# A change to a kernel

A Trainium2 kernel in raw Bass. Each change is traced through the code before it is run; then its result is given, and at the end why.

## The inputs

From the reference program:

~~~python
kernel_name = 'mk_macaron_d1_jaxref_r8_67fd59'
_drawn_inputs = setup_inputs
def setup_inputs(seed: int=0):
    np.random.seed(seed)
    _w = jnp.asarray
    def _L0_attn_setup():
        import jax, jax.numpy as jnp
        import numpy as np
        K_FACTOR = 0.5
        key = jax.random.key(seed)
        k1, k2, k3, k4 = jax.random.split(key, 4)
        B, S, H, I = (1, 256, 512, 1376)
        x = jax.random.normal(k1, (B, S, H), dtype=jnp.float32)
        w_gate = jax.random.normal(k2, (I, H), dtype=jnp.float32) * 0.02
        w_up = jax.random.normal(k3, (I, H), dtype=jnp.float32) * 0.02
        w_down = jax.random.normal(k4, (H, I), dtype=jnp.float32) * 0.02
        return {'x': x, 'w_gate': w_gate, 'w_up': w_up, 'w_down': w_down}
    _L0_attn_in = _L0_attn_setup()
    def _L0_ffn_setup():
        import jax, jax.numpy as jnp
        import numpy as np
        BATCH, SEQ, D = (2, 256, 512)
        K, TOPK, RANK = (64, 16, 16)
        ALPHA = 32.0
        SCALING = ALPHA / RANK
        key = jax.random.key(seed)
        k1, k2, k3, k4 = jax.random.split(key, 4)
        x = jax.random.normal(k1, (BATCH, SEQ, D), dtype=jnp.float32)
        A = jax.random.normal(k2, (K, RANK, D), dtype=jnp.float32) * 0.02
        B = jax.random.normal(k3, (K, D, RANK), dtype=jnp.float32) * 0.02
        Wr = jax.random.normal(k4, (K, D), dtype=jnp.float32) * 0.02
        return {'x': x, 'A': A, 'B': B, 'Wr': Wr}
    _L0_ffn_in = _L0_ffn_setup()
    _d = {'L0_attn_x': _L0_attn_in['x'], 'L0_attn_w_gate': _L0_attn_in['w_gate'], 'L0_attn_w_up': _L0_attn_in['w_up'], 'L0_attn_w_down': _L0_attn_in['w_down'], 'L0_ffn_A': _L0_ffn_in['A'], 'L0_ffn_B': _L0_ffn_in['B'], 'L0_ffn_Wr': _L0_ffn_in['Wr']}
    _x0 = _d['L0_attn_x']
    _d['L0_attn_x'] = jax.random.normal(jax.random.fold_in(jax.random.key(seed), 1), (8, 256, 512), dtype=_x0.dtype)
    del _x0
    return _d
def setup_inputs(seed=0):
    import zlib
    import numpy as np
    out = dict(_drawn_inputs(seed))
    spreads = {}
    factors = {'L0_ffn_A': 2.862, 'L0_ffn_B': 2.707, 'L0_ffn_Wr': 3.135}
    for name, (base, spread) in spreads.items():
        noise = np.random.default_rng([zlib.crc32(name.encode()), seed]).standard_normal(out[name].shape)
        drawn = base * np.exp(spread * noise) if base else spread * noise
        out[name] = jnp.asarray(drawn.astype(out[name].dtype))
    for name, factor in factors.items():
        out[name] = (out[name] * factor).astype(out[name].dtype)
    return out
~~~

## The kernel

This version passes the check below. Parts that the changes do not touch are left out, as marked.

~~~python
from contextlib import ExitStack
import concourse.bass as bass
from concourse import mybir
ALU = mybir.AluOpType
ACT = mybir.ActivationFunctionType
AX = mybir.AxisListType
F32 = mybir.dt.float32
F16 = mybir.dt.float16
BF16 = mybir.dt.bfloat16
I32 = mybir.dt.int32
P = 128
BANK = 512
EPS = 1e-5
TOPK = 16
NEG = -3.0e38
ROUNDS = 7
# ... lines 17 to 19 left out
LEAD = 5
TURNED = 2
# ... lines 22 to 24 left out
        self.name, self.chunks, self.width = name, chunks, width
        self.pieces = []
# ... lines 27 to 35 left out
        self.at, self.bank = at, bank
# ... lines 37 to 41 left out
        self.engine, self.sem, self.count = engine, sem, 0
# ... lines 43 to 46 left out
def build(nc, x, w_r, w_a, w_b, w_g, w_u, w_d, out):
    N, D = x.shape
    KE, KR, I = w_r.shape[1], w_a.shape[1], w_g.shape[1]
    RANK = KR // KE
    NT = N // P
    DC, RC, IC = D // P, KR // P, -(-I // P)
    IPAD = IC * P
# ... lines 54 to 56 left out
    XS = float(2 ** 10)
    GATE_S = 2.0 ** -15
# ... lines 59 to 62 left out
    STAGE = AT_G + IC * D
    MR = Matrix("r", DC, KE, DC, P, 0, 7)
# ... lines 65 to 74 stand in the diff
        calls += [(1, d + LEAD)] if d + LEAD < NT else []
        calls += [(3, d)]
    number = {c: k for k, c in enumerate(calls)}
    with ExitStack() as ctx:
        def sb(name, shape, dt):
            return ctx.enter_context(nc.sbuf_tensor(name, shape, dt))
        def sem(name):
            return ctx.enter_context(nc.semaphore(name))
        ps = ctx.enter_context(nc.psum_tensor("ps", [P, 8 * BANK], F32))
        def bank(b, n=BANK, lo=0):
            return ps[:, b * BANK + lo:b * BANK + lo + n]
        DOWN, COMB, WIDE, EXP, SCORE = 0, 1, 2, 5, 7
        hi = {m.name: sb(f"w_{m.name}_hi", [P, m.chunks, m.width], F16) for m in MATS}
        lo = {m.name: sb(f"w_{m.name}_lo", [P, m.chunks, m.width], F16) for m in MATS}
        mem = sb("mem", [P, STAGE], F32)
# ... lines 90 to 103 left out
        normed = {j: sb(f"normed{j}", [P, D], F32)[:, :] for j in (1, 2)}
        normed[3] = mem[:, at_x + 2 * D:at_x + 3 * D]
# ... lines 106 to 115 left out
        keep = sb("keep", [P, I], F16)
        signs = sb("signs", [P, I], BF16)
        ones = sb("ones", [P, P], BF16)
        scores = sb("scores", [P, KE], F32)
# ... lines 120 to 122 left out
        chosen = sb("chosen", [P, KE], F32)
        weight = sb("weight", [P, KE], F32)
# ... lines 125 to 133 stand in the diff
            cols[name] = cols.get("#", 0)
            cols["#"] = cols[name] + n
            assert cols["#"] <= 64
            return small[:, cols[name]:cols[name] + n]
# ... lines 138 to 142 left out
            for n in ("mag_sum", "thr", "bal", "off", "far", "move"))
        rank2, kth, above, wrong = col("rank2"), col("kth"), col("above"), col("wrong")
# ... lines 145 to 158 stand in the diff
        stored = [sem(f"stored{n}") for n in range(SLOTS)]
        w_loaded = {m.name: [sem(f"w_{m.name}_loaded{n}") for n in range(len(m.pieces))]
# ... lines 161 to 166 stand in the diff
        var_ready = {j: sem(f"var_ready{j}") for j in (1, 2, 3)}
        rstd_half = sem("rstd_half")
        rstd_ready = {j: sem(f"rstd_ready{j}") for j in (1, 2, 3)}
        normed_ready = {j: sem(f"normed_ready{j}") for j in (1, 2, 3)}
        x_hi_ready = {j: sem(f"x_hi_ready{j}") for j in (1, 2, 3)}
        x_lo_ready = {j: sem(f"x_lo_ready{j}") for j in (1, 2, 3)}
        xt_loaded = {j: sem(f"xt_loaded{j}") for j in (1, 2, 3)}
        scored, expert_done, combined = sem("scored"), sem("expert_done"), sem("combined")
        scores_read = sem("scores_read")
        max_ready, exp_ready, routed_ready = sem("max_ready"), sem("exp_ready"), sem("routed_ready")
# ... lines 177 to 180 left out
        up_begun, val_begun = sem("up_begun"), sem("val_begun")
        tanh_ready, gate_ready, mag_ready = sem("tanh_ready"), sem("gate_ready"), sem("mag_ready")
        thr_ready = [sem(f"thr_ready{h}") for h in range(2)]
        counted = [sem(f"counted{h}") for h in range(2)]
# ... lines 185 to 187 left out
        v_hi_ready, v_lo_ready = sem("v_hi_ready"), sem("v_lo_ready")
        vt_hi_loaded, vt_lo_loaded = sem("vt_hi_loaded"), sem("vt_lo_loaded")
        x2_ready = sem("x2_ready")
        dve_chain, pool_chain = sem("dve_chain"), sem("pool_chain")
        def pieces_before(m):
            return sum(len(k.pieces) for k in MATS[:MATS.index(m)])
# ... lines 194 to 211 stand in the diff
        def wait_low(engine, m, piece):
            engine.wait_ge(w_lo_made, pieces_before(m) + piece + 1)
        def slot(t):
            return slots[t % SLOTS]
# ... lines 216 to 220 left out
        def _(sp):
# ... lines 222 to 265 left out
            def turn_p(k):
                turn_p_hi(k)
                turn_p_lo(k)
# ... lines 269 to 276 left out
                sp.wait_ge(v_lo_ready, t + 1)
                sp.dma_start_transpose(vt_lo, v_lo).then_inc(vt_lo_loaded, 16)
# ... lines 279 to 290 stand in the diff
                if d + SLOTS - 1 < NT:
                    load_x(d + SLOTS - 1)
                turn_p(number[3, d])
            load_x(0)
# ... lines 295 to 302 stand in the diff
            turn_x(1, 2)
            load_u(0)
# ... lines 305 to 328 left out
            turn_x(2, 2)
            turn_x(1, LEAD)
# ... lines 331 to 339 stand in the diff
            for d in range(1, FULL):
                tile(d)
            a, b, c, e, f = range(FULL, NT)
            turn_x(2, e)
# ... lines 344 to 368 left out
        def _(pool):
            link = Chain(pool, pool_chain)
# ... lines 371 to 382 stand in the diff
                if t >= 2:
                    pool.wait_ge(flag_ready, t - 1)
# ... lines 385 to 397 left out
            def searches(t, *rounds):
                for n in rounds:
                    search(t, n)
# ... lines 401 to 408 left out
            pool.memset(ones[:, :], 1.0).then_inc(const_made, 1)
            pool.memset(neg_half[:, :], -0.5).then_inc(const_made, 1)
            pool.memset(ident, 0.0).then_inc(const_made, 1)
            for n, damp in enumerate(DAMP):
                link(pool.memset(step_parts[:, n:n + 1], -SPACING / 2 * damp))
            pool.wait_ge(const_made, 3)
# ... lines 415 to 441 stand in the diff
            rstd(2, e)
# ... lines 443 to 458 left out
        def _(pe):
            def three(dst, m, k, cols, x_hi, x_lo, start, stop):
                w_hi, w_lo = hi[m.name][:, k, cols], lo[m.name][:, k, cols]
                pe.matmul(dst, x_hi, w_hi, start=start, stop=False)
                pe.matmul(dst, x_lo, w_hi, start=False, stop=False)
                return pe.matmul(dst, x_hi, w_lo, start=False, stop=stop)
            def norms(m, first=0, end=None):
# ... lines 466 to 475 stand in the diff
                        for b in m.blocks:
                            o, w = b * BANK, min(BANK, m.width - b * BANK)
                            mm = pe.matmul(bank(m.bank, w), ones[0:rows, :],
# ... lines 479 to 482 left out
            def split_done(m, chunk):
                n = m.piece_of(chunk)
                pe.wait_ge(w_hi_made, pieces_before(m) + n + 1)
                wait_low(pe, m, n)
            def busy(n):
                for _ in range(n):
                    pe.matmul(bank(COMB, P), ones[:, :], ones[:, :], start=True, stop=True)
            def turn(t):
                pe.wait_ge(normed_ready[1], t + 1)
                if t:
                    pe.wait_ge(x_lo_ready[1], t)
# ... lines 494 to 499 stand in the diff
                x_hi = [xt_f[k % 2][:, c, :] for c in range(DC)]
                x_lo = [xt_f[k % 2][:, DC + c, :] for c in range(DC)]
                if j == 1 and t < TURNED:
                    pe.wait_ge(x_lo_ready[1], t + 1)
                else:
                    pe.wait_ge(xt_loaded[j], 16 * (t + 1 - (TURNED if j == 1 else 0)))
                if fresh:
                    split_done(MR, 0)
                if k:
                    pe.wait_ge(scores_read, k)
                for c in range(DC):
                    mm = three(bank(SCORE, KE), MR, c, slice(0, KE), x_hi[c], x_lo[c],
                               c == 0, c == DC - 1)
# ... lines 513 to 530 stand in the diff
                            sum_flags(flags_of)
                        for c in range(DC):
                            mm = three(bank(e + o), MA, c, slice(o * BANK, (o + 1) * BANK),
                                       x_hi[c], x_lo[c], c == 0, c == DC - 1)
                mm.then_inc(expert_done, 1)
            def two_turned(dst, m, chunks, x_hi, x_lo, x_lo_loaded, upto, fresh=False):
# ... lines 537 to 542 left out
                for c in range(chunks):
                    mm = pe.matmul(dst, x_lo[:, c, :], hi[m.name][:, c, :], start=False,
                                   stop=c == chunks - 1)
                return mm
# ... lines 547 to 553 stand in the diff
                elif k:
                    pe.wait_ge(added, k)
                two_turned(comb_bank(k), MB, RC, pt_hi[k % 2], pt_lo[k % 2], pt_lo_loaded,
                           16 * (k + 1), fresh).then_inc(combined, 1)
            def wide(m, t, fresh=False, flags_of=None, norms_of=None, begun=None, behind=None):
                xt = xt_2[t % 2]
                for o in range(0, I, BANK):
# ... lines 561 to 567 left out
                    for k in range(DC):
                        if fresh and o == 0:
                            split_done(m, k)
                        mm = three(bank(WIDE + o // BANK, w), m, k, slice(o, o + w),
                                   xt[:, k, :], xt[:, DC + k, :], k == 0, k == DC - 1)
                    if begun is not None and o == BANK:
                        mm.then_inc(begun, 1)
# ... lines 575 to 590 stand in the diff
                    pe.wait_ge(x2_ready, t)
# ... lines 592 to 601 left out
            def tile(d):
# ... lines 603 to 612 stand in the diff
            norms(MR)
# ... lines 614 to 616 left out
            experts(1, 1)
# ... lines 618 to 642 stand in the diff
            for d in range(1, FULL):
# ... lines 644 to 669 left out
        def _(act):
# ... lines 671 to 679 stand in the diff
                                   accum_out=square_sums[0:rows, at:at + 1]).then_inc(squared, 1)
                else:
                    act.activation(squares(m, n).rearrange("p (c w) -> p c w", c=k),
                                   staged(m, c, k, rows), ACT.Square).then_inc(squared, 1)
            def split_hi(m, n):
                c, k, rows = m.pieces[n]
                act.wait_ge(scale_made, MATS.index(m) + 1)
                act.activation(hi[m.name][0:rows, c:c + k, :], staged(m, c, k, rows), ACT.Copy,
                               scale=scale[m.name][0:rows, :]).then_inc(w_hi_made, 1)
# ... lines 689 to 699 left out
            def exps(k):
                act.wait_ge(max_ready, k + 1)
                act.activation(expd[:, :], scores[:, :], ACT.Exp, bias=neg_max, scale=unscale_r
                               ).then_inc(exp_ready, 1)
            def p_to_hi(k):
                act.wait_ge(routed_ready, k + 1)
                if k:
                    act.wait_ge(pt_hi_loaded, 16 * k)
                act.activation(p_hi[:, :], routed[:, :], ACT.Copy).then_inc(p_hi_ready, 1)
            def count(t, n):
                h = t % 2
                act.wait_ge(thr_ready[h], rounds_before(t) + n + 1)
                act.activation(signs[:, :], mags[h], ACT.Sign, bias=thr[h], scale=-1.0,
                               accum_out=bal[h]).then_inc(counted[h], 1)
# ... lines 714 to 719 left out
            def magnitude(t):
                act.wait_ge(gate_ready, t + 1)
                act.activation(mags[t % 2], gate, ACT.Abs, accum_out=mag_sum[t % 2]
                               ).then_inc(mag_ready, 1)
            def v_to_hi(t):
                act.wait_ge(masked_ready, t + 1)
                if t:
                    act.wait_ge(vt_hi_loaded, 16 * t)
                act.activation(v_hi, masked, ACT.Copy).then_inc(v_hi_ready, 1)
            def counts(t, *rounds):
                for n in rounds:
                    count(t, n)
# ... lines 732 to 749 stand in the diff
                count(d + 2, 3)
# ... lines 751 to 758 left out
            for n in range(1, len(MA.pieces)):
                square(MA, n)
# ... lines 761 to 848 stand in the diff
            x_to_hi(2, e)
# ... lines 850 to 891 left out
            p_to_hi(number[3, f])
# ... lines 893 to 922 stand in the diff
                    op0=ALU.mult, op1=ALU.subtract).then_inc(w_lo_made, 1)
            def split_all(m):
                for n in range(len(m.pieces)):
                    split_lo(m, n)
            def norm_stats(j, t):
                if j == 1:
                    dve.wait_ge(x_loaded[t % SLOTS], uses(t))
                elif j == 2:
# ... lines 931 to 943 stand in the diff
                before = t - (TURNED if j == 1 else 0)
                if before:
                    dve.wait_ge(xt_loaded[j], 16 * before)
                dve.tensor_tensor(halves[j][:, D:2 * D], normed[j], halves[j][:, 0:D], ALU.subtract
                                  ).then_inc(x_lo_ready[j], 1)
            def turned_to_lo(t):
                dve.wait_ge(x_hi_ready[1], t + 1)
# ... lines 951 to 959 stand in the diff
                                  ).then_inc(max_ready, 1)
# ... lines 961 to 992 left out
            def add_down(t):
                dve.wait_ge(down_done, t + 1)
                dve.scalar_tensor_tensor(out=slot(t), in0=bank(DOWN), scalar=unscale_m,
                                         in1=slot(t), op0=ALU.mult, op1=ALU.add
                                         ).then_inc(x2_ready, 1)
            def silu(t):
                dve.wait_ge(tanh_ready, t + 1)
                dve.scalar_tensor_tensor(out=gate, in0=gate, scalar=1.0, in1=bank(WIDE, I),
# ... lines 1001 to 1007 stand in the diff
            def gated_ended(t):
                dve.wait_ge(up_done, t + 1)
                dve.scalar_tensor_tensor(out=val[:, 2 * BANK:I], in0=gate[:, 2 * BANK:I], scalar=VAL_S,
                                         in1=bank(WIDE + 2, I - 2 * BANK), op0=ALU.mult, op1=ALU.mult
                                         ).then_inc(val_ready, 1)
# ... lines 1013 to 1039 left out
            def mask(t):
                dve.wait_ge(val_ready, t + 1)
                link(dve.scalar_tensor_tensor(out=masked[:, 0:I], in0=mags[t % 2], scalar=kth, in1=val,
                                              op0=ALU.is_gt, op1=ALU.mult))
# ... lines 1044 to 1085 left out
            def check(t):
# ... lines 1087 to 1092 left out
                dve.memset(spare[:, 4:5], 0.0).then_inc(masked_ready, 1)
            def v_to_lo(t):
# ... lines 1095 to 1097 left out
                dve.tensor_tensor(v_lo, masked, v_hi, ALU.subtract).then_inc(v_lo_ready, 1)
# ... lines 1099 to 1141 stand in the diff
                    x_to_lo(1, d + LEAD + 1)
# ... lines 1143 to 1147 left out
            for j in range(8):
# ... lines 1149 to 1269 stand in the diff
            a, b, c, e, f = range(FULL, NT)
            add_ffn(1, f)
# ... lines 1272 to 1346 left out
def kernel(**inputs):
# ... lines 1348 to 1351 left out
    B, S, D = x.shape
    a, b = inputs["L0_ffn_A"], inputs["L0_ffn_B"]
    K, R, _ = a.shape
# ... lines 1355 to 1370 left out
~~~

## The check

Each version is built for the chip and then run in the instruction-level simulator with its race detector on. The run must end, and the outputs must be finite and agree with the reference within bounds. A version can fail by a data race, a semaphore race, a deadlock, NaN or inf, wrong values, a read of memory that it has not written, or a refusal by the build. The simulator fills memory that was never written with NaN and refuses most reads of bytes that still belong to an earlier tile.

## Change 1, to the kernel above

~~~diff
--- before.py
+++ after.py
@@ -65,10 +65,10 @@
     MA = Matrix("a", DC, KR, 1, P, AT_A, 5)
     MB = Matrix("b", RC, D, 2, P, AT_B, 0)
     MG = Matrix("g", DC, I, 1, P, AT_G, 2)
-    MU = Matrix("u", DC, I, 1, P, 0, 0)
+    MU = Matrix("u", DC, I, 1, P, 0, 2)
     MD = Matrix("d", IC, D, 2, LAST, AT_G, 0)
     MATS = [MR, MA, MB, MG, MU, MD]
-    WHOLE = [MR, MB, MD]
+    WHOLE = [MR, MA, MB, MU, MD]
     dram = {"r": w_r, "a": w_a, "b": w_b, "g": w_g, "u": w_u, "d": w_d}
     calls = [(1, t) for t in range(LEAD)]
     for d in range(NT):
@@ -125,9 +125,9 @@
         flag = sb("flag", [P, 2], BF16)
         small = sb("small", [P, 64], F32)
         ints = sb("ints", [P, 16], I32)
-        stats = {j: sb(f"stats{j}", [P, 6], F32) for j in (1, 2, 3)}
-        mv = {j: sb(f"mv{j}", [P, 2], F32) for j in (1, 2, 3)}
-        rvar = {j: sb(f"rvar{j}", [P, 2], F32) for j in (1, 2, 3)}
+        stats = {j: [sb(f"stats{j}_{h}", [P, 6], F32) for h in range(2)] for j in (1, 2, 3)}
+        mv = {j: [sb(f"mv{j}_{h}", [P, 2], F32) for h in range(2)] for j in (1, 2, 3)}
+        rvar = {j: [sb(f"rvar{j}_{h}", [P, 2], F32) for h in range(2)] for j in (1, 2, 3)}
         neg_half = sb("neg_half", [P, 1], F32)
         cols = {}
         def col(name, n=1):
@@ -145,14 +145,16 @@
         unscale_r, unscale_f, unscale_g, unscale_m = (
             col(n) for n in ("unscale_r", "unscale_f", "unscale_g", "unscale_m"))
         scale = {m.name: col("scale_" + m.name) for m in MATS}
-        half_exp = {m.name: col("half_exp_" + m.name) for m in MATS}
-        norm2 = col("norm2")
+        norm2 = {m.name: col("norm2_" + m.name) for m in MATS}
+        norm_part = {m.name: col("norm_part_" + m.name) for m in MATS}
+        inverse = {n: col("inverse_" + n) for n in ("r", "ab", "g", "gud")}
+        product = col("product")
         spare = sb("spare", [P, 16], F32)
         steps = [sb(f"steps{h}", [P, 8], F32) for h in range(2)]
         step_parts = sb("step_parts", [P, 8], F32)
-        square_sums = sb("square_sums", [P, 16], F32)
+        square_sums = sb("square_sums", [P, 32], F32)
         square_tops = square_sums[:, :].bitcast(BF16)
-        exp_sum, b_off, b_far = spare[:, 0:1], spare[:, 1:2], spare[:, 2:3]
+        b_off, b_far = spare[:, 1:2], spare[:, 2:3]
         greater = spare[:, 8:16]
         flagged = ints[:, 8:9]
         x_loaded = [sem(f"x_loaded{n}") for n in range(SLOTS)]
@@ -161,6 +163,8 @@
                     for m in MATS}
         const_made = sem("const_made")
         squared, norm_summed, scale_made = sem("squared"), sem("norm_summed"), sem("scale_made")
+        a_right_squared, norm_ready, inverse_made = (
+            sem("a_right_squared"), sem("norm_ready"), sem("inverse_made"))
         w_hi_made = sem("w_hi_made")
         w_lo_made = sem("w_lo_made")
         turned = sem("turned")
@@ -194,18 +198,22 @@
         def squares(m, n):
             c, k, rows = m.pieces[n]
             place = {"r": signs[:, :], "a": hi["u"], "b": lo["u"], "g": hi["d"], "u": lo["d"],
-                     "d": mem[:, 2 * IPAD:4 * IPAD]}[m.name]
+                     "d": (signs, keep)[n % 2][:, :]}[m.name]
+            if m is MD:
+                return place.bitcast(BF16)[0:rows, 0:k * m.width]
             if m.name in "abgu":
                 place = place.rearrange("p c w -> p (c w)")
             return place.bitcast(BF16)[0:rows, c * m.width:(c + k) * m.width]
         def banks_of(k):
             return WIDE + 1 if k in (1, 3) else EXP
         def comb_bank(k):
-            return bank(WIDE if k == len(calls) - 2 else COMB)
+            return bank({1: DOWN, len(calls) - 2: WIDE}.get(k, COMB))
         def rounds_before(t):
             return ROUNDS * (t // 2)
         def sum_at(m, n):
             return sum(len(k.pieces) for k in WHOLE[:WHOLE.index(m)]) + n
+        def right_sum_at(n):
+            return sum(len(k.pieces) for k in WHOLE) + n
         def staged(m, c, n, rows):
             a = mem[0:rows, m.at + c * m.width:m.at + (c + n) * m.width]
             return a.rearrange("p (c w) -> p c w", c=n)
@@ -279,12 +287,8 @@
             def tile(d):
                 turn_x(3, d)
                 store(d - 1)
-                if d == 1:
-                    turn_p(number[1, d + LEAD])
-                    turn_v(d + 1)
-                else:
-                    turn_v(d + 1)
-                    turn_p(number[1, d + LEAD])
+                turn_v(d + 1)
+                turn_p(number[1, d + LEAD])
                 turn_x(2, d + 3)
                 if d + LEAD + 1 < NT:
                     turn_x(1, d + LEAD + 1)
@@ -295,8 +299,8 @@
             load_w(MR, 0)
             load_w(MA, 0, 1, 2, 3)
             load_x(1)
+            load_x(2)
             load_w(MB, 0, 1, 2, 3)
-            load_x(2)
             load_x(3)
             load_w(MG, 0, 1, 2, 3)
             load_x(4)
@@ -331,9 +335,9 @@
             turn_v(0)
             load_x(7)
             turn_p(number[1, LEAD])
+            turn_x(2, 3)
             turn_x(3, 0)
             turn_v(1)
-            turn_x(2, 3)
             turn_p(number[3, 0])
             turn_x(1, LEAD + 1)
             load_x(SLOTS - 1)
@@ -371,12 +375,27 @@
             halfway = [0]
             def rstd(j, t):
                 pool.wait_ge(var_ready[j], t + 1)
-                pool.tensor_scalar(rvar[j][:, 0:1], mv[j][:, 1:2], EPS, XS ** -2, ALU.add, ALU.mult
-                                   ).then_inc(rstd_half, 1)
+                h = t % 2 if j == 1 else 0
+                pool.tensor_scalar(rvar[j][h][:, 0:1], mv[j][h][:, 1:2], EPS, XS ** -2,
+                                   ALU.add, ALU.mult).then_inc(rstd_half, 1)
                 halfway[0] += 1
                 pool.wait_ge(rstd_half, halfway[0])
-                pool.tensor_tensor(rvar[j][:, 1:2], rvar[j][:, 0:1], neg_half[:, :], ALU.pow
+                pool.tensor_tensor(rvar[j][h][:, 1:2], rvar[j][h][:, 0:1], neg_half[:, :], ALU.pow
                                    ).then_inc(rstd_ready[j], 1)
+            def make_scale(m):
+                pool.wait_ge(norm_ready, MATS.index(m) + 1)
+                link(pool.tensor_scalar(norm_part[m.name], norm2[m.name], 2.0 ** -30, 2.0 ** -120,
+                                        ALU.mult, ALU.max))
+                pool.tensor_tensor(scale[m.name], norm_part[m.name], neg_half[:, :], ALU.pow
+                                   ).then_inc(scale_made, 1)
+            def make_inverse(names, by):
+                pool.wait_ge(scale_made, max([m.name for m in MATS].index(n) for n in names) + 1)
+                part = scale[names[0]]
+                for n in names[1:]:
+                    link(pool.tensor_tensor(product, part, scale[n], ALU.mult))
+                    part = product
+                pool.tensor_scalar(inverse[names], part, by, 2.0 ** -120, ALU.mult, ALU.max
+                                   ).then_inc(inverse_made, 1)
             def aim(t):
                 h = t % 2
                 pool.wait_ge(mag_ready, t + 1)
@@ -415,27 +434,36 @@
             pool.affine_select(out=ident, in_=ident, compare_op=ALU.not_equal, fill=1.0, base=0,
                                pattern=[[-1, P]], channel_multiplier=1).then_inc(const_made, 1)
             rstd(1, 0)
+            make_scale(MR)
+            make_inverse("r", XS)
+            make_scale(MA)
             rstd(1, 1)
             rstd(1, 2)
             rstd(1, 3)
+            make_scale(MB)
+            make_inverse("ab", XS * GATE_S)
             rstd(1, 4)
+            make_scale(MG)
+            make_inverse("g", 2 * XS)
             rstd(2, 0)
+            make_scale(MU)
             rstd(2, 1)
+            rstd(2, 2)
             aim(0)
-            searches(0, 0, 1)
-            rstd(2, 2)
-            searches(0, 2, 3, 4)
+            make_scale(MD)
+            make_inverse("gud", 2.0 ** -25)
+            search(0, 0)
             rstd(1, LEAD)
-            search(0, 5)
+            searches(0, 1, 2, 3, 4, 5)
             aim(1)
             searches(1, 0, 1, 2, 3, 4)
+            rstd(2, 3)
+            search(1, 5)
             rstd(3, 0)
-            search(1, 5)
             aim(2)
-            rstd(2, 3)
-            search(2, 0)
+            searches(2, 0, 1, 2, 3)
             rstd(1, LEAD + 1)
-            searches(2, 1, 2, 3, 4, 5)
+            searches(2, 4, 5)
             for d in range(1, FULL):
                 tile(d)
             a, b, c, e, f = range(FULL, NT)
@@ -466,10 +494,17 @@
                 for n, (c, k, rows) in list(enumerate(m.pieces))[first:end]:
                     pe.wait_ge(squared, pieces_before(m) + n + 1)
                     if m in WHOLE:
+                        last = n == len(m.pieces) - 1
                         top = 2 * sum_at(m, n) + 1
-                        pe.matmul(bank(m.bank, 1), ones[0:rows, :],
-                                  square_tops[0:rows, top:top + 1], start=n == 0,
-                                  stop=n == len(m.pieces) - 1).then_inc(norm_summed, 1)
+                        mm = pe.matmul(bank(m.bank, 1), ones[0:rows, :],
+                                       square_tops[0:rows, top:top + 1], start=n == 0,
+                                       stop=last and m is not MA)
+                        if m is MA:
+                            pe.wait_ge(a_right_squared, n + 1)
+                            top = 2 * right_sum_at(n) + 1
+                            mm = pe.matmul(bank(m.bank, 1), ones[:, :], square_tops[:, top:top + 1],
+                                           start=False, stop=last)
+                        mm.then_inc(norm_summed, 1)
                         continue
                     sq = squares(m, n)
                     for q in range(k):
@@ -494,6 +529,23 @@
                 for c in range(DC):
                     mm = pe.transpose(bank(DOWN, P, c * P), normed[1][:, c * P:(c + 1) * P], ident)
                 mm.then_inc(turned, 1)
+            def experts_begun(e, x_hi, x_lo, turn_of):
+                for c in range(DC + 1):
+                    for o in range(2):
+                        dst, cols = bank(e + o), slice(o * BANK, (o + 1) * BANK)
+                        if c < DC:
+                            pe.wait_ge(w_hi_made, pieces_before(MA) + c + 1)
+                            pe.matmul(dst, x_hi[c], hi["a"][:, c, cols], start=c == 0, stop=False)
+                            pe.matmul(dst, x_lo[c], hi["a"][:, c, cols], start=False, stop=False)
+                    if c == 1:
+                        turn(turn_of)
+                    for o in range(2):
+                        dst, cols = bank(e + o), slice(o * BANK, (o + 1) * BANK)
+                        if c:
+                            wait_low(pe, MA, c - 1)
+                            mm = pe.matmul(dst, x_hi[c - 1], lo["a"][:, c - 1, cols], start=False,
+                                           stop=c == DC)
+                return mm
             def experts(j, t, fresh=False, norms_of=None, turn_of=None, flags_of=None):
                 k = number[j, t]
                 e = banks_of(k)
@@ -513,18 +565,11 @@
                 mm.then_inc(scored, 1)
                 if norms_of is not None:
                     norms(norms_of)
-                if turn_of is not None:
-                    busy(12)
-                    turn(turn_of)
                 if k > 1:
                     pe.wait_ge(routed_ready, k if k > LEAD - 1 else k - 1)
                 if fresh:
-                    busy(4)
-                    for c in range(DC):
-                        split_done(MA, c)
-                        for o in range(2):
-                            mm = three(bank(e + o), MA, c, slice(o * BANK, (o + 1) * BANK),
-                                       x_hi[c], x_lo[c], c == 0, c == DC - 1)
+                    busy(16)
+                    mm = experts_begun(e, x_hi, x_lo, turn_of)
                 else:
                     for o in range(2):
                         if o and flags_of is not None:
@@ -547,7 +592,9 @@
             def combine(j, t, fresh=False):
                 k = number[j, t]
                 pe.wait_ge(pt_hi_loaded, 16 * (k + 1))
-                if k == len(calls) - 2:
+                if k == 1:
+                    pe.wait_ge(x_lo_ready[1], TURNED)
+                elif k == len(calls) - 2:
                     pe.wait_ge(val_ready, NT)
                 elif k == len(calls) - 1:
                     pe.wait_ge(added, k - 1)
@@ -575,16 +622,16 @@
                 return mm
             def gates(t, fresh=False, norms_of=None):
                 pe.wait_ge(xt_loaded[2], 16 * (t + 1))
-                last = t == NT - 1
-                if last:
-                    pe.wait_ge(val_begun, 1)
+                early = t in (2, NT - 1)
+                if early:
+                    pe.wait_ge(val_begun, 1 if t == 2 else 2)
                 elif t:
                     pe.wait_ge(val_ready, t)
-                wide(MG, t, fresh, norms_of=norms_of, behind=t if last else None
+                wide(MG, t, fresh, norms_of=norms_of, behind=t if early else None
                      ).then_inc(gate_done, 1)
             def ups(t, fresh=False, flags_of=None):
                 pe.wait_ge(gate_ready, t + 1)
-                wide(MU, t, fresh, flags_of, begun=up_begun if t == NT - 2 else None
+                wide(MU, t, fresh, flags_of, begun=up_begun if t in (1, NT - 2) else None
                      ).then_inc(up_done, 1)
             def down(t, fresh=False):
                 if t:
@@ -603,10 +650,9 @@
                 down(d)
                 combine(3, d - 1)
                 gates(d + 2)
-                if d > 1:
-                    sum_flags(d + 1)
+                sum_flags(d + 1)
                 experts(1, d + LEAD)
-                ups(d + 2, flags_of=d + 1 if d == 1 else None)
+                ups(d + 2)
                 experts(3, d)
                 combine(1, d + LEAD)
             pe.wait_ge(const_made, 4)
@@ -618,25 +664,26 @@
             norms(MB)
             experts(1, 2)
             experts(1, 3)
+            combine(1, 0, fresh=True)
             norms(MG)
-            combine(1, 0, fresh=True)
             combine(1, 1)
             pe.wait_ge(scale_made, 4)
             norms(MU)
             experts(1, 4)
+            combine(1, 2)
             pe.wait_ge(routed_ready, LEAD - 1)
+            pe.wait_ge(scale_made, 5)
             gates(0, fresh=True)
-            combine(1, 2)
+            combine(1, 3)
+            norms(MD)
             ups(0, fresh=True)
-            combine(1, 3)
-            pe.wait_ge(scale_made, 5)
-            gates(1, norms_of=MD)
             combine(1, 4)
+            gates(1)
+            experts(1, LEAD)
             pe.wait_ge(scale_made, 6)
             ups(1, flags_of=0)
-            experts(1, LEAD)
+            gates(2)
             down(0, fresh=True)
-            gates(2)
             combine(1, LEAD)
             ups(2, flags_of=1)
             experts(3, 0)
@@ -671,9 +718,14 @@
             def square(m, n):
                 c, k, rows = m.pieces[n]
                 act.wait_ge(w_loaded[m.name][n], 16)
-                if m is MD and n == 0:
-                    wait_low(act, MU, len(MU.pieces) - 1)
-                if m in WHOLE:
+                if m is MD and n >= 2:
+                    act.wait_ge(squared, pieces_before(m) + n - 1)
+                if m is MA:
+                    at = sum_at(m, n)
+                    act.activation(squares(m, n)[:, 0:BANK], staged(m, c, k, rows)[:, 0, 0:BANK],
+                                   ACT.Square, accum_out=square_sums[:, at:at + 1]
+                                   ).then_inc(squared, 1)
+                elif m in WHOLE:
                     at = sum_at(m, n)
                     act.activation(squares(m, n).rearrange("p (c w) -> p c w", c=k),
                                    staged(m, c, k, rows), ACT.Square,
@@ -732,18 +784,13 @@
             def tile(d):
                 x_to_hi(3, d)
                 tanh(d + 2)
-                if d > 1:
-                    v_to_hi(d + 1)
+                v_to_hi(d + 1)
                 magnitude(d + 2)
                 exps(number[1, d + LEAD])
                 count(d + 2, 0)
                 p_to_hi(number[1, d + LEAD])
-                if d == 1:
-                    v_to_hi(d + 1)
-                    x_to_hi(2, d + 3)
                 count(d + 2, 1)
-                if d > 1:
-                    x_to_hi(2, d + 3)
+                x_to_hi(2, d + 3)
                 count(d + 2, 2)
                 if d + LEAD + 1 < NT:
                     x_to_hi(1, d + LEAD + 1)
@@ -761,88 +808,86 @@
             split_hi(MA, 0)
             split_hi(MA, 1)
             split_hi(MA, 2)
+            split_hi(MA, 3)
             turned_to_hi(1)
-            split_hi(MA, 3)
             square(MB, 0)
-            square(MB, 1)
             x_to_hi(1, 2)
+            for n in range(1, len(MB.pieces)):
+                square(MB, n)
             exps(0)
-            square(MB, 2)
-            square(MB, 3)
             square(MG, 0)
             p_to_hi(0)
+            exps(1)
+            square(MG, 1)
             x_to_hi(1, 3)
-            square(MG, 1)
-            exps(1)
             split_hi(MB, 0)
             split_hi(MB, 1)
             p_to_hi(1)
+            exps(2)
             split_hi(MB, 2)
             split_hi(MB, 3)
-            exps(2)
             square(MG, 2)
             square(MG, 3)
             p_to_hi(2)
             exps(3)
-            square(MU, 0)
             x_to_hi(1, 4)
-            square(MU, 1)
+            for n in range(len(MU.pieces)):
+                square(MU, n)
             split_hi(MG, 0)
-            square(MU, 2)
+            split_hi(MG, 1)
             p_to_hi(3)
             x_to_hi(2, 0)
-            square(MU, 3)
-            split_hi(MG, 1)
             split_hi(MG, 2)
             split_hi(MG, 3)
             for n in range(len(MU.pieces)):
                 split_hi(MU, n)
+            x_to_hi(2, 1)
+            exps(4)
+            for n in range(len(MD.pieces)):
+                square(MD, n)
             tanh(0)
-            x_to_hi(2, 1)
-            square(MD, 0)
-            square(MD, 1)
+            p_to_hi(4)
             magnitude(0)
+            x_to_hi(2, 2)
+            act.wait_ge(squared, pieces_before(MD) + len(MD.pieces))
             count(0, 0)
-            square(MD, 2)
-            exps(4)
+            split_hi(MD, 0)
             count(0, 1)
-            square(MD, 3)
+            split_hi(MD, 1)
+            x_to_hi(1, LEAD)
             count(0, 2)
-            square(MD, 4)
-            square(MD, 5)
+            split_hi(MD, 2)
             count(0, 3)
-            p_to_hi(4)
+            split_hi(MD, 3)
             count(0, 4)
-            split_hi(MD, 0)
-            split_hi(MD, 1)
+            split_hi(MD, 4)
             count(0, 5)
             tanh(1)
-            x_to_hi(2, 2)
+            split_hi(MD, 5)
             count(0, 6)
-            x_to_hi(1, LEAD)
             magnitude(1)
-            for n in range(2, len(MD.pieces)):
-                split_hi(MD, n)
-            count(1, 0)
+            counts(1, 0, 1, 2)
             v_to_hi(0)
-            counts(1, 1, 2)
             exps(number[1, LEAD])
             count(1, 3)
             p_to_hi(number[1, LEAD])
-            counts(1, 4, 5)
+            tanh(2)
+            count(1, 4)
+            magnitude(2)
+            count(1, 5)
+            x_to_hi(2, 3)
+            count(1, 6)
             x_to_hi(3, 0)
-            count(1, 6)
-            tanh(2)
-            magnitude(2)
-            count(2, 0)
+            act.wait_ge(counted[1], ROUNDS)
+            counts(2, 0, 1, 2)
             v_to_hi(1)
+            count(2, 3)
             exps(number[3, 0])
-            count(2, 1)
-            x_to_hi(2, 3)
+            count(2, 4)
             p_to_hi(number[3, 0])
-            count(2, 2)
+            count(2, 5)
             x_to_hi(1, LEAD + 1)
-            counts(2, 3, 4, 5, 6)
+            count(2, 6)
             for d in range(1, FULL):
                 tile(d)
             a, b, c, e, f = range(FULL, NT)
@@ -893,30 +938,31 @@
         @block.vector
         def _(dve):
             link = Chain(dve, dve_chain)
-            def make_scale(m):
+            def read_norm(m):
                 dve.wait_ge(norm_summed, pieces_before(m) + len(m.pieces))
                 if m in WHOLE:
-                    link(dve.tensor_copy(norm2, bank(m.bank, 1)))
+                    op = dve.tensor_copy(norm2[m.name], bank(m.bank, 1))
                 else:
-                    link(dve.tensor_reduce(norm2, bank(m.bank, min(BANK, m.width)), AX.X, ALU.max))
-                link(dve.tensor_scalar(ints[:, 2:3], norm2.bitcast(I32), 24, None,
-                                       ALU.logical_shift_right))
-                link(dve.tensor_scalar(ints[:, 3:4], ints[:, 2:3], -1.0, 205.0, ALU.mult, ALU.add))
-                dve.tensor_scalar(scale[m.name].bitcast(I32), ints[:, 3:4], 23, None,
-                                  ALU.logical_shift_left).then_inc(scale_made, 1)
-                dve.wait_ge(scale_made, MATS.index(m) + 1)
-                link(dve.tensor_scalar(half_exp[m.name], ints[:, 2:3], 1.0, None, ALU.mult))
-            def make_unscale(dst, names, plus):
-                total_exp = half_exp[names[0]]
-                for n in names[1:]:
-                    link(dve.tensor_tensor(exp_sum, total_exp, half_exp[n], ALU.add))
-                    total_exp = exp_sum
-                link(dve.tensor_scalar(ints[:, 4:5], total_exp, float(plus), 0.0, ALU.add, ALU.max))
-                link(dve.tensor_scalar(dst.bitcast(I32), ints[:, 4:5], 23, None,
-                                       ALU.logical_shift_left))
+                    op = dve.tensor_reduce(norm2[m.name], bank(m.bank, min(BANK, m.width)), AX.X,
+                                           ALU.max)
+                op.then_inc(norm_ready, 1)
+            def make_unscale(dst, names):
+                dve.wait_ge(inverse_made, list(inverse).index(names) + 1)
+                link(dve.reciprocal(dst, inverse[names]))
+            def square_right(n):
+                c, k, rows = MA.pieces[n]
+                half = staged(MA, c, k, rows)[:, 0, BANK:KR]
+                at = right_sum_at(n)
+                dve.wait_ge(w_loaded["a"][n], 16)
+                dve.scalar_tensor_tensor(out=squares(MA, n)[:, BANK:KR], in0=half, scalar=1.0,
+                                         in1=half, op0=ALU.mult, op1=ALU.mult,
+                                         accum_out=square_sums[:, at:at + 1]
+                                         ).then_inc(a_right_squared, 1)
             def split_lo(m, n):
                 c, k, rows = m.pieces[n]
                 dve.wait_ge(w_hi_made, pieces_before(m) + n + 1)
+                if n == 0:
+                    dve.wait_ge(scale_made, MATS.index(m) + 1)
                 dve.scalar_tensor_tensor(
                     out=lo[m.name][0:rows, c:c + k, :], in0=staged(m, c, k, rows),
                     scalar=scale[m.name][0:rows, :], in1=hi[m.name][0:rows, c:c + k, :],
@@ -931,13 +977,15 @@
                     dve.wait_ge(added, number[1, t] + 1)
                 else:
                     dve.wait_ge(x2_ready, t + 1)
-                link(dve.bn_stats(stats[j][:, :], slot(t)))
-                dve.bn_aggr(mv[j][:, :], stats[j][:, :]).then_inc(var_ready[j], 1)
+                h = t % 2 if j == 1 else 0
+                link(dve.bn_stats(stats[j][h][:, :], slot(t)))
+                dve.bn_aggr(mv[j][h][:, :], stats[j][h][:, :]).then_inc(var_ready[j], 1)
             def norm_apply(j, t):
                 dve.wait_ge(rstd_ready[j], t + 1)
                 if j == 1 and 0 < t <= TURNED:
                     dve.wait_ge(turned, t)
-                dve.tensor_scalar(normed[j], slot(t), mv[j][:, 0:1], rvar[j][:, 1:2],
+                h = t % 2 if j == 1 else 0
+                dve.tensor_scalar(normed[j], slot(t), mv[j][h][:, 0:1], rvar[j][h][:, 1:2],
                                   ALU.subtract, ALU.mult).then_inc(normed_ready[j], 1)
             def x_to_lo(j, t):
                 dve.wait_ge(x_hi_ready[j], t + 1)
@@ -951,9 +999,14 @@
                 dve.tensor_tensor(xt_f[t % 2][:, DC:2 * DC, :],
                                   bank(DOWN).rearrange("p (c t) -> p c t", c=DC),
                                   xt_f[t % 2][:, 0:DC, :], ALU.subtract).then_inc(x_lo_ready[1], 1)
+            def read_scores(k):
+                dve.wait_ge(scored, k + 1)
+                if k:
+                    dve.wait_ge(exp_ready, k)
+                dve.tensor_copy(scores[:, :], bank(SCORE, KE)).then_inc(scores_read, 1)
             def choose(k):
-                dve.wait_ge(scored, k + 1)
-                dve.tensor_copy(scores[:, :], bank(SCORE, KE)).then_inc(scores_read, 1)
+                if k > LEAD:
+                    read_scores(k)
                 dve.wait_ge(scores_read, k + 1)
                 link(dve.max(top_a, scores[:, :]))
                 dve.tensor_scalar(neg_max, top_a[:, 0:1], unscale_r, -1.0, ALU.mult, ALU.mult
@@ -1001,7 +1054,7 @@
                                          op0=ALU.add, op1=ALU.mult).then_inc(gate_ready, 1)
             def gated_begun(t):
                 dve.wait_ge(gate_ready, t + 1)
-                dve.wait_ge(up_begun, 1)
+                dve.wait_ge(up_begun, 1 if t == 1 else 2)
                 dve.scalar_tensor_tensor(out=val[:, 0:2 * BANK], in0=gate[:, 0:2 * BANK], scalar=VAL_S,
                                          in1=bank(WIDE, 2 * BANK), op0=ALU.mult, op1=ALU.mult
                                          ).then_inc(val_begun, 1)
@@ -1099,43 +1152,24 @@
             def tile(d):
                 k1, k3 = number[1, d + LEAD], number[3, d]
                 add_ffn(1, d + LEAD - 1)
-                if d == 1:
-                    add_down(d)
-                    norm_stats(3, d)
-                    add_ffn(3, d - 1)
-                    norm_apply(3, d)
-                    select(d + 1)
-                    silu(d + 2)
-                    mask(d + 1)
-                    x_to_lo(3, d)
-                    norm_stats(2, d + 3)
+                select(d + 1)
+                mask(d + 1)
+                add_down(d)
+                norm_stats(3, d)
+                add_ffn(3, d - 1)
+                norm_apply(3, d)
+                x_to_lo(3, d)
+                check(d + 1)
+                silu(d + 2)
+                choose(k1)
+                v_to_lo(d + 1)
+                route(k1)
+                apply_route(k1)
+                norm_stats(2, d + 3)
+                if d + LEAD + 1 < NT:
                     norm_stats(1, d + LEAD + 1)
-                    choose(k1)
-                    route(k1)
-                    apply_route(k1)
-                    norm_apply(2, d + 3)
-                    check(d + 1)
-                    p_to_lo(k1)
-                    v_to_lo(d + 1)
-                else:
-                    select(d + 1)
-                    mask(d + 1)
-                    add_down(d)
-                    norm_stats(3, d)
-                    add_ffn(3, d - 1)
-                    norm_apply(3, d)
-                    x_to_lo(3, d)
-                    check(d + 1)
-                    silu(d + 2)
-                    choose(k1)
-                    v_to_lo(d + 1)
-                    route(k1)
-                    apply_route(k1)
-                    norm_stats(2, d + 3)
-                    if d + LEAD + 1 < NT:
-                        norm_stats(1, d + LEAD + 1)
-                    p_to_lo(k1)
-                    norm_apply(2, d + 3)
+                p_to_lo(k1)
+                norm_apply(2, d + 3)
                 x_to_lo(2, d + 3)
                 if d + LEAD + 1 < NT:
                     norm_apply(1, d + LEAD + 1)
@@ -1149,121 +1183,136 @@
                 link(dve.memset(evens[:, j:j + 1], 2.0 * j))
             norm_stats(1, 0)
             norm_apply(1, 0)
-            make_scale(MR)
-            make_unscale(unscale_r, "r", 39)
+            read_norm(MR)
+            square_right(0)
             turned_to_lo(0)
             split_lo(MR, 0)
+            square_right(1)
+            make_unscale(unscale_r, "r")
+            square_right(2)
+            square_right(3)
+            read_norm(MA)
             norm_stats(1, 1)
-            make_scale(MA)
+            read_scores(0)
+            norm_stats(1, 2)
+            split_lo(MA, 0)
             norm_apply(1, 1)
-            split_lo(MA, 0)
             split_lo(MA, 1)
-            norm_stats(1, 2)
             split_lo(MA, 2)
+            norm_apply(1, 2)
+            split_lo(MA, 3)
             turned_to_lo(1)
-            split_lo(MA, 3)
-            norm_apply(1, 2)
+            x_to_lo(1, 2)
             choose(0)
-            x_to_lo(1, 2)
             norm_stats(1, 3)
             route(0)
+            read_scores(1)
             apply_route(0)
             norm_apply(1, 3)
             choose(1)
+            read_norm(MB)
+            p_to_lo(0)
             x_to_lo(1, 3)
-            make_scale(MB)
-            make_unscale(unscale_f, "ab", -24)
-            p_to_lo(0)
             route(1)
+            split_lo(MB, 0)
             apply_route(1)
+            read_scores(2)
+            split_lo(MB, 1)
             choose(2)
-            split_lo(MB, 0)
-            split_lo(MB, 1)
+            make_unscale(unscale_f, "ab")
+            norm_stats(1, 4)
             p_to_lo(1)
             split_lo(MB, 2)
+            route(2)
             split_lo(MB, 3)
-            route(2)
             apply_route(2)
+            norm_apply(1, 4)
+            read_scores(3)
             choose(3)
-            norm_stats(1, 4)
-            make_scale(MG)
-            make_unscale(unscale_g, "g", 38)
+            p_to_lo(2)
+            x_to_lo(1, 4)
             add_ffn(1, 0)
             norm_stats(2, 0)
-            norm_apply(1, 4)
-            p_to_lo(2)
-            x_to_lo(1, 4)
+            read_norm(MG)
             route(3)
             apply_route(3)
             norm_apply(2, 0)
             split_lo(MG, 0)
+            read_norm(MU)
+            p_to_lo(3)
+            split_lo(MG, 1)
+            x_to_lo(2, 0)
             add_ffn(1, 1)
-            x_to_lo(2, 0)
             norm_stats(2, 1)
-            split_lo(MG, 1)
-            make_scale(MU)
+            make_unscale(unscale_g, "g")
             split_lo(MG, 2)
+            read_scores(4)
             split_lo(MG, 3)
-            p_to_lo(3)
             norm_apply(2, 1)
-            split_all(MU)
+            choose(4)
             x_to_lo(2, 1)
+            split_lo(MU, 0)
+            add_ffn(1, 2)
+            norm_stats(2, 2)
+            split_lo(MU, 1)
+            route(4)
+            apply_route(4)
+            split_lo(MU, 2)
+            split_lo(MU, 3)
             silu(0)
+            norm_apply(2, 2)
             wait_low(dve, MU, len(MU.pieces) - 1)
             link(dve.memset(masked[:, I:IPAD], 0.0))
             if LAST < P:
                 link(dve.memset(hi["d"][LAST:P, IC - 1, :], 0.0))
                 link(dve.memset(lo["d"][LAST:P, IC - 1, :], 0.0))
-            add_ffn(1, 2)
-            norm_stats(2, 2)
-            choose(4)
-            route(4)
-            apply_route(4)
-            norm_apply(2, 2)
+            read_norm(MD)
+            p_to_lo(4)
+            add_ffn(1, 3)
+            x_to_lo(2, 2)
+            norm_stats(1, LEAD)
+            split_lo(MD, 0)
+            norm_apply(1, LEAD)
             gated(0)
-            add_ffn(1, 3)
-            norm_stats(1, LEAD)
-            p_to_lo(4)
-            make_scale(MD)
-            make_unscale(unscale_m, "gud", -82)
-            split_lo(MD, 0)
+            x_to_lo(1, LEAD)
             split_lo(MD, 1)
-            norm_apply(1, LEAD)
+            make_unscale(unscale_m, "gud")
+            split_lo(MD, 2)
+            add_ffn(1, 4)
+            split_lo(MD, 3)
+            split_lo(MD, 4)
             silu(1)
-            x_to_lo(2, 2)
-            x_to_lo(1, LEAD)
             select(0)
             mask(0)
+            read_scores(LEAD)
+            gated_begun(1)
             check(0)
-            split_lo(MD, 2)
+            gated_ended(1)
+            choose(number[1, LEAD])
             v_to_lo(0)
-            for n in range(3, len(MD.pieces)):
-                split_lo(MD, n)
-            gated(1)
-            choose(number[1, LEAD])
+            split_lo(MD, 5)
             route(number[1, LEAD])
             apply_route(number[1, LEAD])
-            add_ffn(1, 4)
+            silu(2)
             p_to_lo(number[1, LEAD])
             norm_stats(2, 3)
-            norm_stats(1, LEAD + 1)
+            norm_apply(2, 3)
             add_down(0)
             norm_stats(3, 0)
+            x_to_lo(2, 3)
             norm_apply(3, 0)
-            silu(2)
             x_to_lo(3, 0)
             select(1)
             mask(1)
             check(1)
+            gated(2)
+            v_to_lo(1)
             choose(number[3, 0])
-            v_to_lo(1)
-            norm_apply(2, 3)
-            gated(2)
             route(number[3, 0])
-            x_to_lo(2, 3)
             apply_route(number[3, 0])
+            norm_stats(1, LEAD + 1)
+            p_to_lo(number[3, 0])
             norm_apply(1, LEAD + 1)
-            p_to_lo(number[3, 0])
             x_to_lo(1, LEAD + 1)
             for d in range(1, FULL):
                 tile(d)
~~~

### Trace

1. The hunks, in order.
- MU's norm moves to bank 2. MA and MU join `WHOLE`.
- `stats/mv/rvar` gain two slots. `small` gets new columns, and `square_sums` has 32 columns.
- New semaphores are `a_right_squared`, `norm_ready` and `inverse_made`.
- MD squares go to `signs`/`keep`. `comb_bank(1)` becomes bank 0.
- SP, Pool, PE, ACT and DVE orders change. Scales come from Pool `pow`, unscales from DVE `reciprocal`.
- `experts_begun` interleaves banks 5 and 6 with `turn`. `read_scores` is split from `choose`.
- `ups(1)`/`gates(2)` use the begun/ended form. `tile` loses its d == 1 case.

2. Scale arithmetic. Old scale was 2^(78-e) with e = bits>>24, near 2^15/norm. New is (norm2·2^-30)^-0.5 = 2^15/norm. Old biased unscale exponents were 39, -24, 38 and -82. The new factors XS=2^10, XS·GATE_S=2^-5, 2·XS=2^11 and 2^-25 give 127-88=39, 127-151=-24, 127-89=38 and 127-234+25=-82. All agree.

3. Do whole-matrix norms cost precision? A norm is about 0.057·sqrt(524288)=41, so scale is about 794 and scaled weights near 45. For MU, 16.8 gives about 1950 and weights near 39. The fp16 hi and lo parts remain in useful range. Both engines form the same `staged*scale`, so a non-power-of-two scale only adds fp32 rounding.

4. Sum columns: 1+4+4+4+6 = 19, plus 4 right halves = 23, below 32. PE reads each after `squared`, and the right ones after `a_right_squared` n+1. MD's two-chunk piece is 1024 wide, inside I=1376. MA's squares need 4096 of 5504 columns in `hi["u"]`.

5. The `small` budget grows by 17-7=10 columns, against `assert cols["#"] <= 64`. Printed names take 12+4+4+6+17=43. The remaining declarations are left out, so this cannot be totalled.

6. Semaphore order. `read_norm` runs MR, MA, MB, MG, MU, MD, and so does Pool `make_scale`. `inverse_made` runs r, ab, g, gud, matching `list(inverse).index`. ACT's `squared` and `w_hi_made` and DVE's `w_lo_made` also keep matrix order. Each has one incrementing engine.

7. Is MA's norm in bank 5 read before `experts_begun` writes it? PE waits `w_hi_made`, which waits `scale_made` 2, then `norm_ready` 2, DVE's read. Ordered. For `turn(1)`: PE needs `normed_ready[1]` 2 before any low wait; DVE does `split_lo(MA,0)`, `norm_apply(1,1)`, which needs `turned` 1 only. `norm_apply(1,2)` needs `turned` 2, and PE issues that before `wait_low(MA,0)`. No cycle.

8. Bank 2: `WIDE + 1` is 3, so experts k=1,3 use banks 3,4. `norms(MG)` uses 2; `norms(MU)` follows `scale_made` 4; `gates(0)` follows the new `scale_made` 5 and `routed_ready` 4. Closed.

9. Bank 0: `combine(1,1)` waits `x_lo_ready[1]` 2, so the turned tiles are read. MB's norm is read because fresh `combine(1,0)` waited on MB's splits. `norms(MD)` follows `combine(1,3)`, which waits `added` 3, so add_ffn k=1 has read. `down(0)` follows `scale_made` 6.

10. `squares(MD)`: pieces 0,2,4 share `signs` and 1,3,5 share `keep`; for n=2 ACT waits `squared` base+1, piece 0 done. All are awaited before `count(0,0)`. DVE's first `select(0)` follows `read_norm(MD)`. The removed MU-low wait guarded the old `mem` destination, which is no longer used there. `magnitude(0)` follows `gate_ready`, issued after DVE's MU splits. `tanh(0)` preceded that wait before too, but its body and `gate`'s placement are left out.

11. Double slots: `norm_stats(1,2)` uses slot 0 after `norm_apply(1,0)`; (1,3) uses slot 1 after `norm_apply(1,1)`; (1,4) comes after `norm_apply(1,2)`; (1,5) after `norm_apply(1,3)`. j=2 alternates stats and apply on slot 0. Pool rewrites `rvar` only after `var_ready`, so the earlier reader has finished.

12. `read_scores`: calls 0 to 5 are printed, later ones inside `choose`. Call 1 waits `exp_ready` 1, so ACT has read the old scores. It sits between `route(0)` and `apply_route(0)`; the latter's body is hidden, though its inputs appear to be weights and expert banks. PE waits `scores_read` k before rewriting bank 7.

13. Start-up cycle hunt. `combine(1,3)` needs `added` 3; DVE reaches `add_ffn(1,2)` after `choose(4)`, whose score precedes `combine(1,2)` on PE. `norms(MD)` needs ACT past `exps(4)`, which needs only `choose(4)`. `silu(0)` needs `tanh(0)`, after the MD squares. `read_norm(MD)` precedes `add_ffn(1,3)`, which frees `combine(1,4)`. `norm_apply(1,LEAD)` needs Pool past `search(0,0)`; ACT issues `count(0,0)` earlier. No cycle among the printed lines.

14. `ups(1)`, `gates(2)`. `up_begun` reaches 1 at o=512 of `ups(1)`, 2 at NT-2. `gated_begun(1)` reads banks 2,3; `gates(2)` waits `val_begun` 1 with `behind=2`, as the final tile does. `tanh(2)` writes `gate` after `gates(2)` ends, hence after `val_ready` 2 if the hidden `behind` lines wait as named. `select(0)` and `mask(0)` precede `gated_begun(1)`, so `sum_flags(0)` is not starved.

15. Could `check(0)` need the old `val`? `gated_begun(1)` now overwrites it first. `mask(0)` has already consumed it; only a hidden repair path could reread it. The body is left out, and such a path would matter only if the search missed a row.

16. Later starts: `tanh(2)` before `count(1,4)` needs `gated_ended(1)`, preceding all its dependents. `rstd(2,3)` follows `norm_stats(2,3)`; `search(1,5)` has `count(1,5)`. Pool's `searches(2,0..3)` then `rstd(1,6)` match ACT: `exps(6)` after `count(2,3)`. The added `counted[1]` wait for 7 orders `signs`. `tile(1)` takes the form that d > 1 already used, with `val_ready` 3 for `gates(3)`.

17. Weighing. No certain fault appears. The riskiest access is `gates(2)` overwriting banks 2,3 under a half-read `ups(1)`, closed by `pe.wait_ge(val_begun, 1 if t == 2 else 2)`. Residual risks are the hidden column total and the `check` body. The forecast is a pass.

Verdict before the run: it passes the check (chance of passing: 77 in 100).

### Result

The version passed the check.

## Why change 1 passed

A near version failed with a data race:

~~~text
RaceCondition: Single-core race (core 0)
WRITE(scores) without proper synchronization with prior op READ(scores) which is Activation instruction #18, but this WRITE is only synchronized with Activation instructions through #14.
Prior Instruction I-5915 : ACT Activation wait:S[max_ready]>=1 out=[dt.float32@expd_set:[[64, 128], [1, 64]]] in=[dt.float32@scores_set:[[64, 128], [1, 64]], dt.float32@small_set:[[64, 128], [1, 1]], dt.float32@small_set+19:[[64, 128], [1, 1]], 0] func=ActivationFunctionType.Exp  update:S[exp_ready]++1
[cut]
~~~

From that version to this one:

~~~diff
--- before.py
+++ after.py
@@ -339,6 +339,6 @@
             turn_x(3, 0)
             turn_v(1)
+            turn_p(number[3, 0])
             turn_x(1, LEAD + 1)
-            turn_p(number[3, 0])
             load_x(SLOTS - 1)
             for d in range(1, FULL):
@@ -462,7 +462,7 @@
             rstd(3, 0)
             aim(2)
-            searches(2, 0, 1)
+            searches(2, 0, 1, 2, 3)
             rstd(1, LEAD + 1)
-            searches(2, 2, 3, 4, 5)
+            searches(2, 4, 5)
             for d in range(1, FULL):
                 tile(d)
@@ -883,9 +883,10 @@
             v_to_hi(1)
             count(2, 3)
-            x_to_hi(1, LEAD + 1)
             exps(number[3, 0])
             count(2, 4)
             p_to_hi(number[3, 0])
-            counts(2, 5, 6)
+            count(2, 5)
+            x_to_hi(1, LEAD + 1)
+            count(2, 6)
             for d in range(1, FULL):
                 tile(d)
@@ -1001,4 +1002,6 @@
             def read_scores(k):
                 dve.wait_ge(scored, k + 1)
+                if k:
+                    dve.wait_ge(exp_ready, k)
                 dve.tensor_copy(scores[:, :], bank(SCORE, KE)).then_inc(scores_read, 1)
             def choose(k):
@@ -1203,6 +1206,6 @@
             choose(0)
             norm_stats(1, 3)
+            route(0)
             read_scores(1)
-            route(0)
             apply_route(0)
             norm_apply(1, 3)
@@ -1303,13 +1306,13 @@
             mask(1)
             check(1)
-            norm_stats(1, LEAD + 1)
             gated(2)
-            norm_apply(1, LEAD + 1)
             v_to_lo(1)
-            x_to_lo(1, LEAD + 1)
             choose(number[3, 0])
             route(number[3, 0])
             apply_route(number[3, 0])
+            norm_stats(1, LEAD + 1)
             p_to_lo(number[3, 0])
+            norm_apply(1, LEAD + 1)
+            x_to_lo(1, LEAD + 1)
             for d in range(1, FULL):
                 tile(d)
~~~

The weak point is `scores`, a single buffer. DVE's `read_scores(k)` overwrites it while ACT's `exps(k-1)` may still be reading it. The change splits this copy out of `choose` and, for calls 0, 1, 2, 4 and 5, issues it earlier; `read_scores(3)` stands directly before `choose(3)`. `dve.wait_ge(exp_ready, k)` keeps it right: `exps` is the printed reader on ACT and increments `exp_ready` on completion, so count k means that exps 0 to k-1 have ended.

The near version lacked that wait and placed `read_scores(1)` before `route(0)`. Its message names an `Exp` with `wait:S[max_ready]>=1`, which is `exps(0)`, as Activation instruction #18; the write was ordered only through #14. The message as cut does not print the writer. It is likely `read_scores(1)`, since PE's `scored` says nothing about ACT's `exps(0)`. The passing version adds the wait and also puts `route(0)` first; the wait alone was not run.

In the kernel before the change the copy stood in `choose(k)`, and `choose(1)` came after `route(0)` and `apply_route(0)`. An `exp_ready` wait there probably covered it, but those bodies are left out.

The rule comes from the message and agrees with the Trainium skill's overview: engines run in parallel and are ordered only by semaphores.

On a chip. No chip run of this version is shown, and a pass in the simulator leaves that open.

The trace in hindsight. The forecast was right. Step 12 decided the race that the near run shows: "Call 1 waits `exp_ready` 1, so ACT has read the old scores." Step 17 ranked `gates(2)` as riskiest instead; no run tests its `val_begun` wait alone.

Recounted: 19 + 4 = 23 square sums, a growth of 10 columns, exponents 39, -24, 38 and -82.

The pass settles step 5's column total and, for the check's inputs, step 15's doubt about `check(0)`. Step 5's 43, step 12's view of `apply_route`, step 14's `behind` and step 15's repair path rested on left-out lines.

To carry over. When the copy into a single buffer is split out of a routine and issued earlier, find the other engine's last reader of the old contents and check that a wait on the writer's engine ahead of the copy covers that reader's completion.
